# A change to a kernel

A Trainium2 kernel in raw Bass. Each change is traced through the code before it is run; then its result is given, and at the end why.

## The inputs

From the reference program:

~~~python
kernel_name = 'mk_lm_tower_d1_tok_ids256_r4_1c4cf9'
~~~

The reference program's inputs, by name, type and shape:

~~~text
x: int32 [8, 256]
L0_tok_byte_embed: float32 [64, 32]
L0_tok_channel_embed: float32 [4, 32]
L0_tok_start_token: float32 [32]
L0_tok_in_w: float32 [64, 32]
L0_tok_in_b: float32 [64]
L0_tok_conv_w: float32 [6, 64, 64, 3]
L0_tok_conv_b: float32 [6, 64]
L0_tok_pw_w: float32 [6, 64, 64]
L0_tok_pw_b: float32 [6, 64]
L0_tok_out1_w: float32 [64, 64]
L0_tok_out1_b: float32 [64]
L0_tok_out2_w: float32 [64, 64]
L0_tok_out2_b: float32 [64]
L0_attn_Q: float32 [8, 64, 64]
L0_attn_E: float32 [8, 64, 64]
L0_ffn_ln1_w: float32 [64]
L0_ffn_ln2_w: float32 [64]
L0_ffn_wq: float32 [64, 64]
L0_ffn_wk: float32 [32, 64]
L0_ffn_wv: float32 [32, 64]
L0_ffn_wo: float32 [64, 64]
L0_ffn_router_w: float32 [8, 64]
L0_ffn_w1: float32 [8, 170, 64]
L0_ffn_w2: float32 [8, 64, 170]
L0_ffn_w3: float32 [8, 170, 64]
~~~

## The kernel

This version passes the check below. Parts that the changes do not touch are left out, as marked.

~~~python
import concourse.bass as bass
from concourse import mybir
from contextlib import ExitStack
import numpy as np
B, T, C, V, EMB = 8, 256, 64, 64, 32
LAYERS, TAPS, PAD = 6, 3, 64
HEADS = 8
NH, NKV, HD = 4, 2, 16
NE, HID, MAIN = 8, 170, 128
REM = HID - MAIN
PAIRS, TILES, P = 4, 16, 128
RC = 3
# ... lines 13 to 18 left out
ROW_M = 6 * HD
K_ROWS = ROW_M + 3 * NH
ATT_SCALE, FFN_SCALE, HH_SCALE = 64.0, 16.0, 4.0
def tower(nc, x, tcn_w, tcn_b, out2_b, emb, in_b, attn_q, attn_e, qkv_w, wo_t, ln1, ln2, router,
# ... lines 23 to 26 left out
    AX = mybir.AxisListType.X
    NBLK = 3 * LAYERS + LAYERS + 2
    ctx = ExitStack()
    with ctx:
        def sb(name, shape, dt=f32):
            return ctx.enter_context(nc.sbuf_tensor(name, shape, dt))
        def sem(name):
            return ctx.enter_context(nc.semaphore(name))
        banks = ctx.enter_context(nc.psum_tensor("bank", [P, 8, 512], f32))
        bank = [banks[:, i, :] for i in range(8)]
# ... lines 37 to 44 left out
        qkT = early[:, 0:TILES * 6 * P // 2].bitcast(bf16).rearrange("p (g n t) -> p g n t", n=6, t=P)
# ... lines 46 to 66 left out
        L = sb("L", [P, TILES, V])
        h = sb("h", [P, TILES, V])
        cen = sb("cen", [P, 2, 4, V])
        sqr = sb("sqr", [P, 2, 4, V])
        ex = sb("ex", [P, 2, 4, V])
        stat = sb("stat", [P, 16, TILES])
# ... lines 73 to 77 left out
        sTs = sb("sTs", [P, TILES, P], f16)
# ... lines 79 to 92 left out
        xf = sb("xf", [P, TILES, C])
        hx = sb("hx", [P, TILES, C])
# ... lines 95 to 102 left out
        hTs = sb("hTs", [P, TILES, P], f16)
        rope = sb("rope", [P, 4, 96])
        rot = sb("rot", [P, 4, 96])
        qst = sb("qst", [P, 2, 4, 6, 6, HD], bf16)
        qst_row = qst[:, :, :, :, :, :].rearrange("p a b c d e -> p (a b c d e)")
# ... lines 108 to 115 stand in the diff
        yT = sb("yT", [P, 2, T])
        ym = oT[:, :, :, :].rearrange("p a b c -> p (a b c)").rearrange("p (u a n c) -> p u a n c", u=2, a=2, n=NH)
        cenB = qw[:, 0:2, :].rearrange("p a (b v) -> p (a b) v", v=V)
# ... lines 119 to 121 left out
        rw = sb("rw", [P, NE])
        rwh = sb("rwh", [P, 2, NE], f16)
# ... lines 124 to 127 left out
        w2h = sb("w2h", [P, 2, NE, C], f16)
        w2xh = sb("w2xh", [P, 2, NE, C], f16)
        w2in = hTs[:, :, :].rearrange("p a b -> p (a b)").bitcast(f32)
        w2s = w2in[:, 0:NE * C].rearrange("p (e c) -> p e c", c=C)
        w2x = w2in[:, NE * C:2 * NE * C].rearrange("p (e c) -> p e c", c=C)
        x2 = idx[:, :, :].rearrange("p a b -> p (a b)").bitcast(f32).rearrange("p (g c) -> p g c", c=C)
        fTs = onehot[:, :, :].rearrange("p a b -> p (a b)").bitcast(f16).rearrange("p (g c) -> p g c", c=P)
        lg = sb("lg", [P, 4, 4, NE])
        ge = sqr[:, 0, :, :].rearrange("p a (i j) -> p a i j", j=NE)
        gt = sqr[:, 1, :, :].rearrange("p a (i j) -> p a i j", j=NE)
        lowidx = sb("lowidx", [P, NE, NE])
        gate = sb("gate", [P, TILES, NE])
        sil = qT[:, :, 3, :]
        moe = qst[:, :, :, :, :, :].rearrange("p a b c d e -> p (a b c d e)")[:, 0:4 * 2 * NE * C].bitcast(f32) \
            .rearrange("p (k t e c) -> p k t e c", k=NE // 2, t=4, e=2)
        fin = L
        names = ["ld_tok", "ld_emb", "ld_tcn0", "ld_tcn1", "ld_lns", "ld_attn", "ld_ffn", "ld_w1", "ld_w3", "ld_w2", "stored", "wlow_ready", "high_cast", "lns_ready",
# ... lines 145 to 147 left out
                 "var_ready", "rstd_ready", "s_ready", "shl0_ready", "shl_ready", "h_ready", "tr32_ps", "tr16_ps",
                 "sTs_ready", "turned_ready", "carried_ps", "M_ps", "M_ready", "q_ps", "q_ready", "om_ps",
                 "om_ready", "seconds_ready", "o_ps", "o_ready", "o_high", "o_low", "e_ps", "h2_ready", "cen2_ready", "var2_ready", "rstd2_ready", "hr_ready", "hsplit_ready", "rq_ready", "v2_ready", "parts0_ready", "copies0_ready", "parts1_ready", "copies1_ready", "trh_ps", "hTs_ready", "qkv_ps", "rope_ready",
# ... lines 151 to 157 stand in the diff
        QKV_BANK = (3, 3, 7, 1)
        QUERY_BANK = ((2, 3, 2, 3), (3, 0, 1, 3), (3, 0, 3, 0), (0, 1, 0, 1))
# ... lines 160 to 171 stand in the diff
        @block.sync
        def _(sp):
            sp.dma_start(ids[:, 1:T], x[:, 0:T - 1]).then_inc(S["ld_tok"], 16)
# ... lines 175 to 187 left out
            sp.dma_start(b2bc[:, :], out2_b[:, :].to_broadcast([P, V])).then_inc(S["ld_tcn1"], 16)
# ... lines 189 to 199 left out
            for wm, wr, ws, s in ((w1m, w1r, w1s, "ld_w1"), (w3m, w3r, w3s, "ld_w3")):
                for half in range(2):
                    q = slice(64 * half, 64 * half + 64)
                    sp.dma_start(ws[q, 0:NE, :], wm[:, :, :]).then_inc(S[s], 16)
                    sp.dma_start(ws[q, NE:CH - 1, 0:RC * REM],
                                 wr[:, 0:2 * RC, :].rearrange("c (k j) r -> c k (j r)", j=RC)).then_inc(S[s], 16)
                    sp.dma_start(ws[q, CH - 1, 0:2 * REM],
                                 wr[:, 2 * RC:NE, :].rearrange("c j r -> c (j r)")).then_inc(S[s], 16)
            sp.dma_start(w2s[:, :, :], w2m[:, :, :]).then_inc(S["ld_w2"], 16)
            for j in range(RC):
                sp.dma_start(w2x[REM * j:REM * j + REM, j:NE:RC, :], w2r[:, j:NE:RC, :]).then_inc(S["ld_w2"], 16)
            for half in range(2):
# ... lines 212 to 214 left out
                tt = cos_t.rearrange("(a p) c -> p a c", a=2)
                sp.dma_start(cos4[:, 2 * half:2 * half + 2, :], tt).then_inc(S["ld_ffn"], 16)
                tt = sin_t.rearrange("(a p) c -> p a c", a=2)
                sp.dma_start(sin4[:, 2 * half:2 * half + 2, :], tt).then_inc(S["ld_ffn"], 16)
            sp.wait_ge(S["bd_zero"], 3)
            for n_ in range(NH):
# ... lines 221 to 223 left out
            ov = out.rearrange("(hf p) (tt q) c -> q p hf tt c", hf=2, tt=2)
# ... lines 225 to 229 left out
        def _(pool):
            n = [0]
            def link(ins):
                n[0] += 1
                ins.then_inc(S["gchain"], 1)
                pool.wait_ge(S["gchain"], n[0])
# ... lines 236 to 252 left out
            nc.gpsimd.memset(w1s[:, NE:CH, :], 0.0).then_inc(S["memz"], 1)
            nc.gpsimd.memset(w3s[:, NE:CH, :], 0.0).then_inc(S["memz"], 1)
# ... lines 255 to 297 left out
            def split(dst, src, ready):
                link(nc.gpsimd.tensor_copy(dst[:, :, 0, :], src))
                nc.gpsimd.tensor_tensor(dst[:, :, 1, :], src, dst[:, :, 0, :], ALU.subtract).then_inc(S[ready], 1)
# ... lines 301 to 305 left out
            def key_ones(i):
# ... lines 307 to 310 left out
                for kv in range(NKV):
                    nc.gpsimd.tensor_copy(qkT[ROW_M:K_ROWS, g4, NH + kv, :], headsel[ROW_M:K_ROWS, kv:kv + 1].unsqueeze(2)
                                          .to_broadcast([K_ROWS - ROW_M, 4, P])).then_inc(S["ones_ready"], 1)
# ... lines 314 to 321 left out
            def first_h(p):
                g4 = slice(4 * p, 4 * p + 4)
                pool.wait_ge(S["ln_ready"], 1)
                nc.gpsimd.tensor_tensor(h[:, g4, :], L[:, g4, :], stat[:, 1, g4].unsqueeze(2)
                                        .to_broadcast([P, 4, V]), ALU.subtract).then_inc(S["h_ready"], 1)
# ... lines 327 to 337 left out
            def third_root(p):
                inverse_root(8, 7, p, "ss_ready", "r2_ready")
# ... lines 340 to 344 left out
            def head_sum(b):
# ... lines 346 to 349 left out
                nc.gpsimd.tensor_tensor(x2[:, 2 * b:2 * b + 2, :], m[:, :, 0, :], xf[:, 2 * b:2 * b + 2, :],
                                        ALU.add).then_inc(S["x2_ready"], 1)
                pool.wait_ge(S["x2_ready"], b + 1)
            def both_rows(p):
                g4 = slice(4 * p, 4 * p + 4)
                nc.gpsimd.tensor_tensor(hx[:, g4, :], h[:, g4, :], x2[:, g4, :], ALU.add).then_inc(S["hx_ready"], 1)
                pool.wait_ge(S["hx_ready"], p + 1)
            def low_part(u):
                n_, i = u // CH, u % CH
                pool.wait_ge(S["hi_ready"], u + 1)
                if n_:
                    pool.wait_ge(S["w2_ps"], 16 * (n_ - 1) + 4 * FREED[i] + 4)
# ... lines 362 to 368 left out
            def last_rotary():
# ... lines 370 to 378 left out
                nc.gpsimd.tensor_scalar(vaug[:, TILES - 4:TILES, :, 0:HD],
                                        rq[:, :, 96:128].rearrange("p a (n e) -> p a n e", e=HD), 1.0 / FFN_SCALE,
                                        None, ALU.mult).then_inc(S["v2_ready"], 1)
# ... lines 382 to 405 left out
            def pair_copies(p):
                d_ = qst[:, p % 2, :, :, :, :]
                q_, k_ = slice(0, 4), slice(4, 6)
                for i, (heads, dst, src) in enumerate(((q_, 1, 0), (q_, 2, 0), (q_, 4, 3), (k_, 3, 0), (k_, 5, 0),
                                                       (k_, 4, 1))):
                    nc.gpsimd.tensor_copy(d_[:, :, heads, dst, :], d_[:, :, heads, src, :]) \
# ... lines 412 to 418 left out
            for g in range(TILES):
# ... lines 420 to 451 left out
            low_rows(TILES - 1)
# ... lines 453 to 463 left out
            for b in range(3, B):
                if b in RMS_ROWS:
                    third_split(RMS_ROWS[b])
                if b in RMS_SQUARE and b < B - 1:
                    third_root(RMS_SQUARE[b])
# ... lines 469 to 485 stand in the diff
        @block.scalar
        def _(act):
            def conv_gelu(l, s):
# ... lines 489 to 515 left out
            def high_parts(l):
                if l == 0:
                    act.wait_ge(S["ld_lns"], 64)
                    nc.scalar.mul(lns[:, :], lns[:, :], FFN_SCALE).then_inc(S["lns_ready"], 1)
# ... lines 520 to 527 left out
                elif l == 3:
                    act.wait_ge(S["ld_w2"], 64)
                    for dst, src in ((w2h, w2s), (w2xh, w2x)):
                        nc.scalar.mul(dst[:, 0, :, :], src, FFN_SCALE).then_inc(S["high_cast"], 1)
# ... lines 532 to 553 left out
            def turned_rows(p):
                act.wait_ge(S["tr32_ps"], p + 1)
                nc.scalar.copy(sTd[:, p, :], bank[0][:, :]).then_inc(S["turned_ready"], 1)
# ... lines 557 to 570 left out
            def q_out(p, a):
# ... lines 572 to 576 left out
                nc.scalar.mul(qT[:, p % 2, a, :], bank[QUERY_BANK[p][a]][:, :], 1.0 / ATT_SCALE) \
                    .then_inc(S["q_ready"], 1)
# ... lines 579 to 597 left out
            def first_copies():
                d_ = qst[:, 0, :, :, :, :]
                q_, k_ = slice(0, 4), slice(4, 6)
                for heads, dst, src, parts in ((q_, 1, 0, 1), (q_, 2, 0, 1), (k_, 3, 0, 1), (k_, 5, 0, 1), (q_, 4, 3, 2),
# ... lines 602 to 604 left out
                    nc.scalar.copy(d_[:, :, heads, dst, :], d_[:, :, heads, src, :]).then_inc(S["copies0_ready"], 1)
# ... lines 606 to 614 left out
            for g in range(TILES):
# ... lines 616 to 641 left out
                if g == 3:
                    act.wait_ge(S["lsum_ready"], PAIRS)
                    nc.scalar.activation(stat[:, 1, :], stat[:, 0, :], ACT.Ln).then_inc(S["ln_ready"], 1)
                if g >= TILES - 2:
                    stacked(2 * (g - TILES + 2))
                    stacked(2 * (g - TILES + 2) + 1)
                if g == 12:
                    first_seconds()
                    nc.scalar.activation(warm[:, :], vcol[:, :], ACT.Exp)
            def probs(b, u):
# ... lines 652 to 654 left out
                nc.scalar.activation(pT[:, b % 2, u, :], bank[5 + (3 * b + u) % 2][:, :],
                                     ACT.Exp).then_inc(S["exp2_ready"], 1)
# ... lines 657 to 659 left out
                    act.wait_ge(S["wo_ps"], b - 1)
                nc.scalar.copy(yT[:, b % 2, :], bank[7][:, 0:T]).then_inc(S["yT_ready"], 1)
            def f_rows(p, b_):
# ... lines 663 to 672 stand in the diff
                    .then_inc(S["rq_ready"], 1)
            def second_copies():
                d_ = qst[:, 1, :, :, :, :]
                q_, k_ = slice(0, 4), slice(4, 6)
                for heads, dst, src, parts in ((q_, 1, 0, 1), (q_, 2, 0, 1), (k_, 3, 0, 1), (k_, 5, 0, 1), (q_, 4, 3, 3),
                                               (k_, 4, 1, 4)):
                    act.wait_ge(S["parts1_ready"], parts)
                    nc.scalar.copy(d_[:, :, heads, dst, :], d_[:, :, heads, src, :]).then_inc(S["copies1_ready"], 1)
            def last_copies(first, last):
                d_ = qst[:, 1, :, :, :, :]
                q_, k_ = slice(0, 4), slice(4, 6)
                for heads, dst, src, parts in ((q_, 1, 0, 1), (q_, 2, 0, 1), (k_, 3, 0, 1), (k_, 5, 0, 1), (q_, 4, 3, 3),
                                               (k_, 4, 1, 4))[first:last]:
                    act.wait_ge(S["parts3_ready"], parts)
                    nc.scalar.copy(d_[:, :, heads, dst, :], d_[:, :, heads, src, :]).then_inc(S["copies3_ready"], 1)
            def max_out(b):
                act.wait_ge(S["nmT_ps"], b + 1)
                src = bank[0][ROW_M:K_ROWS, 0:P].bitcast(bf16).rearrange("p (a t) -> p a t", a=2).unsqueeze(2) \
                    .to_broadcast([K_ROWS - ROW_M, 2, 2, P])
                for odd in range(2):
                    r = nc.scalar.mul(qkT[ROW_M:K_ROWS, 2 * b:2 * b + 2, odd:NH:2, :], src,
                                      headsel[ROW_M:K_ROWS, 2 + odd:3 + odd])
                r.then_inc(S["nmT_ready"], 1)
            h_rows(2)
            second_copies()
            max_out(0)
# ... lines 699 to 704 stand in the diff
                    stacked(STACK_B[b, 0])
                if b == 6:
                    f_rows(0, 1)
                for u in range(3):
# ... lines 709 to 712 left out
                        stacked(5)
                    if u == 2 and (b, 1) in STACK_B:
                        stacked(STACK_B[b, 1])
# ... lines 716 to 723 stand in the diff
                    max_out(b + 1)
            probs(B - 1, 0)
# ... lines 726 to 733 stand in the diff
                if n_:
                    act.wait_ge(S["w2_ps"], 16 * (n_ - 1) + 4 * FREED[i] + 4)
                nc.scalar.copy(hhx[:, i, 0, :], hh[:, u % RING, :]).then_inc(S["hi_ready"], 1)
# ... lines 737 to 749 stand in the diff
                nc.scalar.activation(sil[:, u % 2, :], bank[A_BANK[u % 2]][:, :], ACT.Silu,
                                     scale=1.0 / FFN_SCALE).then_inc(S["sil_ready"], 1)
                if u:
# ... lines 753 to 755 left out
        def _(dve):
            n = [0]
            def link(ins):
                n[0] += 1
                ins.then_inc(S["vchain"], 1)
                dve.wait_ge(S["vchain"], n[0])
# ... lines 762 to 769 left out
            link(V_.tensor_scalar(embc[0:EMB, :, :], embp[0:EMB, 0:V].unsqueeze(1).to_broadcast([EMB, 2, V]),
                                  embp[0:EMB, 2 * V:2 * V + 1], None, ALU.add))
            link(V_.tensor_copy(inw2[:, :, :], embp[:, V:2 * V].unsqueeze(1).to_broadcast([EMB + 1, 2, C])))
            V_.tensor_tensor(startc[0:EMB, :], embp[0:EMB, 2 * V + 1:2 * V + 2], embp[0:EMB, 2 * V:2 * V + 1],
                             ALU.add).then_inc(S["embc_ready"], 1)
            dve.wait_ge(S["table_ps"], 1)
            link(V_.tensor_copy(table[0:64, 0:64], bank[4][0:64, 0:64]))
            link(V_.tensor_copy(Xp[:, :, PAD:PAD + 1], bank[4][:, 64:65].unsqueeze(1).to_broadcast([P, 4, 1])))
# ... lines 778 to 784 left out
            def residual(l, s):
# ... lines 786 to 788 left out
                V_.tensor_tensor(x_, x_, hid2[:, 2 * s:2 * s + 2, :], ALU.add).then_inc(S["x_ready"], 1)
            def last_residual(p):
# ... lines 791 to 793 left out
                V_.tensor_tensor(Xp[:, p, PAD:PAD + T], Xp[:, p, PAD:PAD + T], hid2[:, p, :], ALU.add) \
                    .then_inc(S["x_ready"], 1)
            def split16(hi, lo, src, scale, scratch):
                link(V_.tensor_scalar(scratch, src, scale, None, ALU.mult))
                link(V_.tensor_copy(hi, scratch))
                link(V_.tensor_tensor(lo, scratch, hi, ALU.subtract))
            def low(hi_, lo_, src, scale):
                return V_.scalar_tensor_tensor(lo_, src, scale, hi_, ALU.mult, ALU.subtract)
            def attention_low():
                dve.wait_ge(S["high_cast"], 2)
                link(low(qwh[:, 0, :, :], qwh[:, 1, :, :], qw[:, :, :], ATT_SCALE))
                low(ewx[:, 0, :, :], ewx[:, 1, :, :], ew[:, :, :], ATT_SCALE).then_inc(S["wts_ready"], 1)
                dve.wait_ge(S["wts_ready"], 1)
            def up_low(i):
                dve.wait_ge(S["lns_ready"], 1)
                dve.wait_ge(S["high_cast"], 3 + i)
                dst, src = ((w1h, w1s), (w3h, w3s))[i]
                low(dst[:, 0, :, :], dst[:, 1, :, :], src[:, :, :], lns[:, 1:2]).then_inc(S["wlow_ready"], 1)
                dve.wait_ge(S["wlow_ready"], i + 1)
            def down_low():
                for i, (dst, src) in enumerate(((w2h, w2s), (w2xh, w2x))):
                    dve.wait_ge(S["high_cast"], 5 + i)
                    low(dst[:, 0, :, :], dst[:, 1, :, :], src, FFN_SCALE).then_inc(S["w2_cast"], 1)
                dve.wait_ge(S["w2_cast"], 2)
            def router_low():
                dve.wait_ge(S["high_cast"], 8)
                link(low(qkvh[:, 0, :], qkvh[:, 1, :], qkvw[:, :], lns[:, 0:1]))
                low(rwh[:, 0, :], rwh[:, 1, :], rw[:, :], lns[:, 1:2]).then_inc(S["wts_ready"], 1)
# ... lines 822 to 881 left out
            def ln2_a(p):
# ... lines 883 to 885 left out
                V_.tensor_tensor(h[:, g4, :], h[:, g4, :], bank[2][:, 0:256].rearrange("p (a c) -> p a c", a=4),
                                 ALU.add).then_inc(S["h2_ready"], 1)
# ... lines 888 to 914 left out
            def qkv_rows(p):
                src = bank[QKV_BANK[p]][:, :].rearrange("p (a c) -> p a c", a=4)
# ... lines 917 to 927 left out
            def rotary_sums(p):
                src, qk = qkv_rows(p)
# ... lines 930 to 933 left out
                V_.tensor_tensor(rope[:, :, :], qk, rot[:, :, :], ALU.add).then_inc(S["v_ready"], 1)
# ... lines 935 to 974 left out
            for g in range(TILES):
# ... lines 976 to 1009 left out
                    exact_parts()
                if g == 15:
                    rotary(1)
# ... lines 1013 to 1025 stand in the diff
                link(V_.tensor_copy(d_[:, :, :, 0], src))
                link(V_.tensor_tensor(r_, src, d_[:, :, :, 0], ALU.subtract))
                link(V_.tensor_copy(d_[:, :, :, 1], r_))
                V_.tensor_tensor(d_[:, :, :, 2], r_, d_[:, :, :, 1], ALU.subtract).then_inc(S["nms_ready"], 1)
            def shares(b):
# ... lines 1031 to 1033 left out
                for half, b_ in enumerate((2, 7)):
                    heads = slice(2 * half, 2 * half + 2)
                    tiles = bank[b_][:, 0:NWO].rearrange("p (a x) -> p a x", a=2)
                    r_ = rec[:, 2 * b:2 * b + 2, heads]
                    link(V_.reciprocal(r_, tiles[:, :, 2 * C:WOH]))
                    V_.tensor_tensor(ym[:, b % 2, :, heads, :], tiles[:, :, 0:2 * C].rearrange("p a (n c) -> p a n c", n=2),
                                     r_.unsqueeze(3).to_broadcast([P, 2, 2, C]), ALU.mult) \
                        .then_inc(S["ym_ready"], 1)
# ... lines 1042 to 1049 stand in the diff
                g4 = slice(4 * p, 4 * p + 4)
                dve.wait_ge(S["r2_ready"], p + 1)
                if p >= 2:
                    dve.wait_ge(S["fsplit_ready"], p - 1)
                V_.tensor_tensor(s2[:, p % 2, :, :], x2[:, g4, :], bc4(stat[:, 8, g4]), ALU.mult) \
                    .then_inc(S["fs_ready"], 1)
            def b8(ap):
                return ap.unsqueeze(2).to_broadcast([P, 4, NE])
            def router_rows(p, b_):
                dve.wait_ge(S["trf_ps"], p + 1)
                V_.tensor_copy(fTs[:, 4 * p:4 * p + 4, :].rearrange("p a b -> p (a b)"),
                               bank[b_][:, 0:256].bitcast(f16)).then_inc(S["fTs_ready"], 1)
            def router_in(p):
                g4 = slice(4 * p, 4 * p + 4)
                dve.wait_ge(S["rt_ps"], p + 1)
                l_ = lg[:, p, :, :]
                b_, c_ = ROUTE_BANK[p]
# ... lines 1067 to 1082 stand in the diff
                g4 = slice(4 * p, 4 * p + 4)
                link(V_.tensor_tensor(geP, geP, gt[:, :, :, :], ALU.max))
                link(V_.tensor_reduce(gate[:, g4, :], geP, AX, ALU.add))
            def gates(p):
                g4 = slice(4 * p, 4 * p + 4)
                link(V_.scalar_tensor_tensor(gate[:, g4, :], gate[:, g4, :], 1.5, lP, ALU.is_lt, ALU.mult))
                link(V_.tensor_reduce(sumP, lP, AX, ALU.add))
                link(V_.tensor_reduce(stat[:, 9, g4], gate[:, g4, :], AX, ALU.add))
                link(V_.scalar_tensor_tensor(stat[:, 9, g4], sumP, 1e-9, stat[:, 9, g4], ALU.mult, ALU.add))
                link(V_.reciprocal(recP, stat[:, 9, g4]))
                V_.scalar_tensor_tensor(gate[:, g4, :], gate[:, g4, :], 1.0 / (HH_SCALE * FFN_SCALE),
                                        b8(recP), ALU.mult, ALU.mult) \
                    .then_inc(S["gate_ready"], 1)
                dve.wait_ge(S["gate_ready"], p + 1)
# ... lines 1097 to 1109 left out
            for b in range(1, B):
                if b + 1 < B:
                    row_max(b + 1)
                if b in RMS_ROWS:
# ... lines 1114 to 1122 stand in the diff
                    second_rows(3)
                if b in RMS_SQUARE:
                    rms_square(RMS_SQUARE[b])
            def weights_of(n_, k, tt):
                return gate[:, 4 * n_ + tt.start:4 * n_ + tt.stop, 2 * k:2 * k + 2].unsqueeze(3) \
                    .to_broadcast([P, tt.stop - tt.start, 2, C])
            def downs(b_, tt):
                return bank[b_][:, :].rearrange("p (t e c) -> p t e c", t=4, e=2)[:, tt, :, :]
            def mix(n_, k, b_, tt=slice(0, 4)):
                if n_:
                    dve.wait_ge(S["sum_ps"], 2 * (n_ - 1) + k // 2 + 1)
# ... lines 1134 to 1143 stand in the diff
            def result(n_):
                g4 = slice(4 * n_, 4 * n_ + 4)
                dve.wait_ge(S["hx_ready"], n_ + 1)
                dve.wait_ge(S["sum_ps"], 2 * n_ + 2)
                V_.tensor_tensor(fin[:, g4, :], bank[SUM_BANK][:, 0:256].rearrange("p (t c) -> p t c", c=C),
                                 hx[:, g4, :], ALU.add).then_inc(S["fin_ready"], 2)
            def last_odd():
                d_ = downs(DOWN_BANK[1], slice(0, 4))
                dve.wait_ge(S["w2_ps"], 16 * PAIRS - 8)
                V_.tensor_tensor(d_, d_, weights_of(PAIRS - 1, 1, slice(0, 4)), ALU.mult).then_inc(S["odd_mixed"], 1)
            def last_rows_in():
                d_, g4 = downs(DOWN_BANK[1], slice(0, 4)), slice(TILES - 4, TILES)
                dve.wait_ge(S["odd_mixed"], 1)
                dve.wait_ge(S["mix_ready"], 2 * PAIRS - 1)
                link(V_.tensor_tensor(d_, d_, moe[:, 0, :, :, :], ALU.add))
                dve.wait_ge(S["hx_ready"], PAIRS)
                link(V_.tensor_tensor(fin[:, g4, :], d_[:, :, 0, :], hx[:, g4, :], ALU.add))
                V_.tensor_tensor(fin[:, g4, :], d_[:, :, 1, :], fin[:, g4, :], ALU.add).then_inc(S["last_acc"], 4)
            def add_expert(k, e, t_, b_):
                g, n_ = TILES - 4 + t_, 2 * k + e
                return V_.scalar_tensor_tensor(fin[:, g, :], downs(b_, slice(t_, t_ + 1))[:, 0, e, :],
                                               gate[:, g, n_:n_ + 1], fin[:, g, :], ALU.mult, ALU.add)
            def last_even():
                dve.wait_ge(S["w2_ps"], 16 * PAIRS - 4)
                dve.wait_ge(S["last_acc"], 4)
                for e in range(2):
                    for t_ in range(4):
                        if e:
                            dve.wait_ge(S["last_acc"], 5 + t_)
                        add_expert(2, e, t_, DOWN_BANK[0]).then_inc(S["last_acc"], 1)
            def last_result(i):
                first, second = 2 * i, 2 * i + 1
                dve.wait_ge(S["w2_ps"], 16 * PAIRS - 2 + 2 * i)
                dve.wait_ge(S["last_acc"], 12)
                add_expert(3, 0, first, LAST_BANK[i]).then_inc(S["last_odd"], 1)
                add_expert(3, 0, second, LAST_BANK[i]).then_inc(S["last_odd"], 1)
                dve.wait_ge(S["last_odd"], 3 * i + 1)
                add_expert(3, 1, first, LAST_BANK[i]).then_inc(S["last_odd"], 1)
                dve.wait_ge(S["last_odd"], 3 * i + 3)
                add_expert(3, 1, second, LAST_BANK[i]).then_inc(S["fin_ready"], 1)
            for u in range(PAIRS * CH):
# ... lines 1185 to 1187 left out
                dve.wait_ge(S["sil_ready"], u + 1)
                dve.wait_ge(S["b_ps"], u + 1)
                if u >= RING:
                    dve.wait_ge(S["lo_ready"], u - RING + 1)
                V_.scalar_tensor_tensor(hh[:, u % RING, :], bank[B_BANK[u % 2]][:, :], HH_SCALE / FFN_SCALE,
# ... lines 1193 to 1223 stand in the diff
            last_result(0)
            last_result(1)
        @block.tensor
        def _(pe):
            def mm(out_, l_, r_, a, z, skip=False):
                return nc.tensor.matmul(out_, l_, r_, start=a, stop=z, skip_group_check=skip)
            pads = Xp[:, :, 0:PAD].bitcast(bf16)
            def keep_busy(n_, b_):
                for _i in range(n_):
                    mm(bank[b_][:, :].rearrange("p (a t) -> p a t", a=4), pads[:, 0, :], pads, True, True)
# ... lines 1234 to 1250 left out
            def conv(l, s):
# ... lines 1252 to 1256 left out
                for k in range(TAPS):
                    at = PAD - (TAPS - 1 - k) * 2 ** l
                    w, a, z = (TAPS + 1) * l + k, k == 0, k == TAPS - 1
                    for rows_, b_ in ((lo_, 2 * s), (hi_, 2 * s + 1)):
                        for cols_, t_ in ((lo_, 2 * s), (hi_, 2 * s + 1)):
                            r = mm(bank[b_][cols_, 0:T], Wq[rows_, w, :], Xp[rows_, t_, at:at + T], a, z, True)
                r.then_inc(S["conv_ps"], 1)
            def pointwise(l, s):
# ... lines 1265 to 1267 left out
                for rows_, b_ in ((lo_, 4 + 2 * s), (hi_, 5 + 2 * s)):
                    for cols_, t_ in ((lo_, 2 * s), (hi_, 2 * s + 1)):
                        r = mm(bank[b_][cols_, 0:T], Wq[rows_, (TAPS + 1) * l + TAPS, :], hid1[rows_, t_, :], True, True, True)
# ... lines 1271 to 1278 left out
            def logits(p):
                pe.wait_ge(S["out_gelu"], p + 1)
                for tt in range(2):
                    r = mm(bank[4 + p][:, P * tt:P * tt + P], hid1[:, p, P * tt:P * tt + P], Wb[:, 1, :],
# ... lines 1283 to 1306 left out
            def prep(p):
# ... lines 1308 to 1311 left out
                else:
                    pe.wait_ge(S["turned_ready"], p)
                    pe.wait_ge(S["q_ready"], 4 * p)
# ... lines 1315 to 1324 left out
            def outer_sums(p):
                pe.wait_ge(S["sTs_ready"], p + 1)
                if p == 1:
                    pe.wait_ge(S["q_ready"], 7)
                if p == 3:
                    pe.wait_ge(S["q_ready"], 16)
# ... lines 1331 to 1340 left out
            def query(p, a):
# ... lines 1342 to 1345 left out
                if p == 0 and a >= 2:
                    pe.wait_ge(S["q_ready"], a - 1)
                if p in (1, 2):
                    if a == 1:
                        pe.wait_ge(S["turned_ready"], p + 1)
                    elif a == 3 and p == 1:
                        pe.wait_ge(S["q_ready"], 4 * p + 1)
                    elif a != 2 or p == 2:
                        pe.wait_ge(S["q_ready"], 4 * p + max(a - 1, 0))
                if p == 3:
                    if a == 0:
                        pe.wait_ge(S["turned_ready"], 4)
                    elif a >= 2:
                        pe.wait_ge(S["q_ready"], 4 * p + a - 1)
# ... lines 1360 to 1363 left out
            def omega(g):
                p = g // 4
                pe.wait_ge(S["q_ready"], 4 * p + 4)
                pe.wait_ge(S["turned_ready"], p + 1)
# ... lines 1368 to 1377 left out
            def carried(g, phase):
# ... lines 1379 to 1387 left out
                for x, rows_ in enumerate((lo_, hi_)):
# ... lines 1389 to 1392 left out
                    first = phase == 0
# ... lines 1394 to 1410 left out
            def project(g):
                pe.wait_ge(S["o_low"], g + 1)
                if g == 0:
                    pe.wait_ge(S["q_ready"], 3)
# ... lines 1415 to 1421 left out
            def rows(p):
# ... lines 1423 to 1425 left out
                b_ = bank[QKV_BANK[p]]
# ... lines 1427 to 1439 left out
            def stack(g):
# ... lines 1441 to 1452 left out
                if g < 2:
                    pe.wait_ge(S["q_ready"], TILES)
# ... lines 1455 to 1463 left out
            def scores_for_max(b, u):
                pe.wait_ge(S["stk_ready"], 2 * b + (1 if u == 0 else 2))
                U = 3 * b + u
                if U == 0:
                    pe.wait_ge(S["consts"], 11)
                    pe.wait_ge(S["om_ready"], TILES)
# ... lines 1470 to 1496 left out
            def scores_shifted(b, u):
                pe.wait_ge(S["nmT_ready"], b + 1)
                U = 3 * b + u
                if U == 0:
                    pe.wait_ge(S["ones_ready"], 8)
                    pe.wait_ge(S["om_ready"], TILES)
                if U == 1:
                    pe.wait_ge(S["o_ready"], TILES)
# ... lines 1505 to 1551 left out
            def f_transposed(p, b_):
                pe.wait_ge(S["fsplit_ready"], p + 1)
                if p == 0:
                    pe.wait_ge(S["stk_ready"], TILES)
                elif p == 1:
                    pe.wait_ge(S["rexp_in"], 1)
                elif p == 2:
                    pe.wait_ge(S["ym_ready"], TILES)
                else:
                    pe.wait_ge(S["rexp_in"], 3)
# ... lines 1562 to 1671 left out
            def down(n_, k, t_):
                v = 4 * n_ + k
                pe.wait_ge(S["lo_ready"], CH * n_ + FILLED[k])
                if v == 0:
                    pe.wait_ge(S["w2_cast"], 2)
                if v >= 2:
                    pe.wait_ge(S["added" if k % 2 else "mix_ready"], v // 2)
                if v == 0:
                    pe.wait_ge(S["exp2_ready"], 3 * B)
                if v == 1:
                    pe.wait_ge(S["rexp_in"], 2)
                c = slice(P * t_, P * t_ + P)
                b_ = bank[DOWN_BANK[k % 2]]
                parts = ((0, 0), (0, 1), (1, 0))
                groups = {}
                for e in (2 * k, 2 * k + 1):
                    groups.setdefault(e // RC, []).append(e)
                for j, es in groups.items():
                    o = b_[:, P * t_ + C * (es[0] % 2):P * t_ + C * (es[-1] % 2) + C]
                    for n, (x_, w_) in enumerate(parts):
                        mm(o, hhx[:, PLACE[NE + j], x_, c],
                           w2xh[:, w_, es[0]:es[-1] + 1, :].rearrange("p e c -> p (e c)"), n == 0, False)
                    for e in es:
                        o = b_[:, P * t_ + C * (e % 2):P * t_ + C * (e % 2) + C]
                        for n, (x_, w_) in enumerate(parts):
                            r = mm(o, hhx[:, PLACE[e], x_, c], w2h[:, w_, e, :], False, e == es[-1] and n == 2)
                r.then_inc(S["w2_ps"], 1)
            def last_high():
                pe.wait_ge(S["hi_ready"], PAIRS * CH)
                pe.wait_ge(S["sil_ready"], PAIRS * CH)
                pe.wait_ge(S["gate_ready"], PAIRS)
                for t_ in range(4):
                    c, o = slice(P * t_, P * t_ + P), bank[LAST_BANK[t_ // 2]][:, P * t_:P * t_ + P]
                    for w_ in range(2):
                        mm(o, hhx[:, PLACE[NE + 2], 0, c], w2xh[:, w_, NE - 2:NE, :].rearrange("p e c -> p (e c)"),
                           t_ % 2 == 0 and w_ == 0, False)
                        for e in range(2):
                            mm(o[:, C * e:C * e + C], hhx[:, PLACE[NE - 2 + e], 0, c], w2h[:, w_, NE - 2 + e, :], False,
                               False)
            def last_low(t_):
                pe.wait_ge(S["lo_ready"], PAIRS * CH)
                c, o = slice(P * t_, P * t_ + P), bank[LAST_BANK[t_ // 2]][:, P * t_:P * t_ + P]
                mm(o, hhx[:, PLACE[NE + 2], 1, c], w2xh[:, 0, NE - 2:NE, :].rearrange("p e c -> p (e c)"), False, False)
                for e in range(2):
                    r = mm(o[:, C * e:C * e + C], hhx[:, PLACE[NE - 2 + e], 1, c], w2h[:, 0, NE - 2 + e, :], False,
                           t_ % 2 == 1 and e == 1)
                r.then_inc(S["w2_ps"], 1)
            def sum_up(n_, k):
                if n_ < 2 and k == 0:
                    pe.wait_ge(S["rexp_in"], 3 + n_)
                if n_ and k == 0:
                    pe.wait_ge(S["fin_ready"], 2 * n_)
                pe.wait_ge(S["added"], 2 * n_ + k // 2 + 1)
                for e in range(2):
                    r = mm(bank[SUM_BANK][:, 0:4 * C].rearrange("p (t c) -> p t c", c=C), identf[:, :],
                           moe[:, k, :, e, :],
                           k == 0 and e == 0, k == 2 and e == 1)
                r.then_inc(S["sum_ps"], 1)
            for u in range(PAIRS * CH):
# ... lines 1731 to 1734 left out
                for w_, banks_, read, done in ((w1h, A_BANK, "sil_ready", "a_ps"), (w3h, B_BANK, "hh_ready", "b_ps")):
# ... lines 1736 to 1747 left out
                if u == 1:
                    out_rows(B - 1)
                if u == 10:
# ... lines 1751 to 1785 stand in the diff
            down(PAIRS - 1, 2, 3)
            last_high()
            for t_ in range(4):
                last_low(t_)
def kernel(**inputs):
# ... lines 1791 to 1797 left out
        return _np.concatenate(xs, axis=1)
# ... lines 1799 to 1808 left out
    scale = _np.repeat(_np.array([0.25] * NH + [1.0] * NKV, _np.float32), HD)[None] / FFN_SCALE
    cos_t = (_np.tile(_np.cos(ang), (1, NH + NKV)) * scale).astype(_np.float32)
    sin_t = (_np.tile(_np.sin(ang) * sign, (1, NH + NKV)) * scale).astype(_np.float32)
# ... lines 1812 to 1834 left out
~~~

## The check

Each version is built for the chip and then run in the instruction-level simulator with its race detector on. The run must end, and the outputs must be finite and agree with the reference within bounds. A version can fail by a data race, a semaphore race, a deadlock, NaN or inf, wrong values, a read of memory that it has not written, or a refusal by the build. The simulator fills memory that was never written with NaN and refuses most reads of bytes that still belong to an earlier tile.

## Change 1, to the kernel above

~~~diff
--- before.py
+++ after.py
@@ -108,8 +108,6 @@
         selb = qst_row[0:B, 0:4 * P].rearrange("p (a c) -> p a c", c=P)
         idsb = qst_row[0:B, 4 * P:4 * P + T]
         vaug = sb("vaug", [P, TILES, NKV, 32])
-        nmx = sb("nmx", [P, TILES, NH])
-        nmr = sb("nmr", [P, 2, 2, NH])
         nms = ex[:, 0, :, :].rearrange("p a b -> p (a b)").bitcast(bf16).rearrange("p (x a c) -> p x a c", x=2, a=2)
         pT = qT[:, :, 0:3, :]
         rec = sb("rec", [P, TILES, NH])
@@ -151,7 +149,7 @@
                  "parts2_ready", "parts3_ready", "copies3_ready", "v_ready", "split_ready", "stk_ps", "stk_ready", "p1_ps", "max_ready", "nms_ready",
                  "nmT_ps", "nmT_ready", "p2_ps", "exp2_ready", "y_ps", "yT_ready", "wo_ps", "x2_ready", "ym_ready",
                  "ss_ready", "r2_ready", "fs_ready", "fsplit_ready", "trf_ps", "fTs_ready", "rt_ps", "rexp_in",
-                 "rexp_ready", "gate_ready", "a_ps", "b_ps", "sil_ready", "hh_ready", "w2_ps", "mix_ready",
+                 "rexp_ready", "tanh_ready", "eighth_ready", "squared", "gate_ready", "a_ps", "b_ps", "sil_ready", "hh_ready", "w2_ps", "mix_ready",
                  "sum_ps", "added", "odd_mixed", "last_acc", "last_odd", "fin_ready", "wts_ready", "w1cast", "w2_scaled", "w2_cast", "hx_ready", "hi_ready", "lo_ready",
                  "wt_zero_low", "wt_zero_high"]
         S = {n: sem(n) for n in names}
@@ -160,12 +158,16 @@
         STACK_B = {(1, 0): 6, (1, 1): 7, (2, 1): 8, (2, 2): 9, (3, 0): 10, (3, 1): 11, (4, 1): 12, (4, 2): 13,
                    (5, 0): 14, (5, 1): 15}
         RMS_SQUARE, RMS_ROWS = {4: 0, 5: 1, 7: 2}, {5: 0, 6: 1, 8: 2}
-        GATE_STEPS = ((3, 4, 6), (14, 15, 16), (25, 26, 27), (30, 31, 34))
+        GATE_STEPS = ((4, 5, 6, 7), (9, 14, 15, 18), (23, 25, 26, 29), (33, 34, 36, 37))
         ROUTE_BANK = ((1, 0), (1, 0), (2, 256), (2, 288))
         A_BANK, B_BANK, DOWN_BANK, SUM_BANK, LAST_BANK = (0, 4), (3, 5), (6, 1), 2, (0, 7)
         geP = bank[7][:, 0:256].rearrange("p (a i j) -> p a i j", a=4, j=NE)
         lP = bank[7][:, 256:288].rearrange("p (a e) -> p a e", a=4)
         sumP, recP = bank[7][:, 288:292], bank[7][:, 292:296]
+        restP = bank[7][:, 296:360].rearrange("p (x a e) -> p x a e", x=2, a=4)
+        nmxP = bank[0][:, 256:272].rearrange("p (x a n) -> p x a n", x=2, a=2)
+        nmrP = bank[0][:, 272:288].rearrange("p (x a n) -> p x a n", x=2, a=2)
+        ROUTES = (slice(0, 2), slice(2, 3), slice(3, 4))
         def stack_bank(g):
             return g % 2 if g < 4 else 1
         block = ctx.enter_context(nc.Block())
@@ -469,17 +471,16 @@
                 head_sum(b - 1)
                 if b % 2 == 0:
                     both_rows(b // 2 - 1)
+            third_root(2)
             for u in range(PAIRS * CH):
                 low_part(u)
-                if u == 4:
-                    third_root(2)
-                if u == 7:
+                if u == 6:
                     third_split(2)
-                if u == 10:
+                if u == 8:
                     head_sum(B - 1)
                 if u == 13:
                     third_root(3)
-                if u == 16:
+                if u == 17:
                     third_split(3)
                 if u == 24:
                     both_rows(3)
@@ -663,10 +664,17 @@
                 act.wait_ge(S["trf_ps"], p + 1)
                 nc.scalar.copy(fTs[:, 4 * p:4 * p + 4, :].rearrange("p a b -> p (a b)"),
                                bank[b_][:, 0:256].bitcast(f16)).then_inc(S["fTs_ready"], 1)
-            def router_exp(p):
-                act.wait_ge(S["rexp_in"], p + 1)
-                nc.scalar.activation(lg[:, p, :, :], lg[:, p, :, :], ACT.Exp, scale=1.0 / FFN_SCALE) \
-                    .then_inc(S["rexp_ready"], 1)
+            def router_tanh(i):
+                l_ = lg[:, ROUTES[i], :, :]
+                act.wait_ge(S["rexp_in"], ROUTES[i].stop)
+                nc.scalar.activation(l_, l_, ACT.Tanh, scale=1.0 / (16 * FFN_SCALE)).then_inc(S["tanh_ready"], 1)
+            def router_squares(i):
+                l_ = lg[:, ROUTES[i], :, :]
+                act.wait_ge(S["eighth_ready"], i + 1)
+                for k in range(2):
+                    nc.scalar.activation(l_, l_, ACT.Square).then_inc(S["squared"], 1)
+                    act.wait_ge(S["squared"], 2 * i + k + 1)
+                nc.scalar.activation(l_, l_, ACT.Square).then_inc(S["rexp_ready"], 1)
             def last_pair_rows():
                 act.wait_ge(S["qkv_ps"], PAIRS)
                 nc.scalar.copy(rq[:, :, :].rearrange("p a c -> p (a c)"), bank[QKV_BANK[3]][:, :]) \
@@ -699,6 +707,8 @@
             for b in range(B - 1):
                 if b >= 1:
                     y_rows(b - 1)
+                if b == 4:
+                    last_copies(2, 4)
                 if b == 2:
                     h_rows(3)
                 if (b, 0) in STACK_B:
@@ -716,8 +726,10 @@
                     probs(b, u)
                     if u == 0 and b == 2:
                         last_pair_rows()
-                    if u < 2 and b == 4:
-                        last_copies(3 * u, 3 * u + 3)
+                    if u == 1 and b == 3:
+                        last_copies(0, 2)
+                    if u == 0 and b == 4:
+                        last_copies(4, 6)
                 if (b, 2) in STACK_B:
                     stacked(STACK_B[b, 2])
                 if b < B - 2:
@@ -726,8 +738,6 @@
             y_rows(B - 2)
             probs(B - 1, 1)
             probs(B - 1, 2)
-            router_exp(0)
-            router_exp(1)
             def high_part(u):
                 n_, i = u // CH, u % CH
                 act.wait_ge(S["hh_ready"], u + 1)
@@ -737,13 +747,21 @@
             for u in range(PAIRS * CH):
                 if u == 1:
                     y_rows(B - 1)
+                    router_tanh(0)
+                if u == 3:
+                    router_squares(0)
                 if u == 11:
                     f_rows(2, SUM_BANK)
+                if u == 14:
+                    router_tanh(1)
                 if u == 21:
+                    router_squares(1)
+                if u == 25:
                     f_rows(3, SUM_BANK)
-                if u == 24:
-                    router_exp(2)
-                    router_exp(3)
+                if u == 28:
+                    router_tanh(2)
+                if u == 32:
+                    router_squares(2)
                 act.wait_ge(S["a_ps"], u + 1)
                 if u >= 2:
                     act.wait_ge(S["hh_ready"], u - 1)
@@ -1013,13 +1031,16 @@
                     second_rows(2)
             def third_max(b, u):
                 dve.wait_ge(S["p1_ps"], 3 * b + u + 1)
-                g, h0, nh = (2 * b, 0, 4) if u == 0 else (2 * b + 1, 2 * (u - 1), 2)
-                V_.tensor_reduce(nmx[:, g, h0:h0 + nh],
+                if b == 0 and u == 0:
+                    dve.wait_ge(S["turned_ready"], PAIRS)
+                    dve.wait_ge(S["q_ready"], TILES)
+                a, h0, nh = (0, 0, 4) if u == 0 else (1, 2 * (u - 1), 2)
+                V_.tensor_reduce(nmxP[:, b % 2, a, h0:h0 + nh],
                                  bank[4 - (3 * b + u) % 2][:, :].rearrange("p (n s) -> p n s", n=nh),
                                  AX, ALU.max, negate=True).then_inc(S["max_ready"], 1)
             def max_split(b):
                 dve.wait_ge(S["max_ready"], 3 * b + 3)
-                src, r_ = nmx[:, 2 * b:2 * b + 2, :], nmr[:, b % 2, :, :]
+                src, r_ = nmxP[:, b % 2, :, :], nmrP[:, b % 2, :, :]
                 d_ = nms[:, b % 2, :, ROW_M:K_ROWS].rearrange("p a (n k) -> p a n k", k=3)
                 if b >= 2:
                     dve.wait_ge(S["nmT_ps"], b - 1)
@@ -1042,8 +1063,8 @@
             def rms_square(p):
                 g4 = slice(4 * p, 4 * p + 4)
                 dve.wait_ge(S["x2_ready"], 2 * p + 2)
-                link(V_.tensor_tensor(sqr[:, p % 2, :, :], x2[:, g4, :], x2[:, g4, :], ALU.mult))
-                link(V_.tensor_reduce(stat[:, 10, g4], sqr[:, p % 2, :, :], AX, ALU.add))
+                link(V_.tensor_tensor(sqr[:, 0, :, :], x2[:, g4, :], x2[:, g4, :], ALU.mult))
+                link(V_.tensor_reduce(stat[:, 10, g4], sqr[:, 0, :, :], AX, ALU.add))
                 V_.tensor_scalar(stat[:, 7, g4], stat[:, 10, g4], 1.0 / C, 1e-6, ALU.mult, ALU.add) \
                     .then_inc(S["ss_ready"], 1)
             def rms_rows(p):
@@ -1067,16 +1088,27 @@
                 ps = bank[b_][:, c_:c_ + 4 * NE].rearrange("p (a e) -> p a e", a=4)
                 link(V_.tensor_reduce(stat[:, 10, g4], ps, AX, ALU.max))
                 V_.tensor_tensor(l_, ps, b8(stat[:, 10, g4]), ALU.subtract).then_inc(S["rexp_in"], 1)
+            def eighth_root(i):
+                dve.wait_ge(S["tanh_ready"], i + 1)
+                l_ = lg[:, ROUTES[i], :, :]
+                rest = restP[:, 0:ROUTES[i].stop - ROUTES[i].start, :, :]
+                link(V_.tensor_scalar(rest, l_, -1.0, 1.0, ALU.mult, ALU.add))
+                link(V_.reciprocal(rest, rest))
+                V_.scalar_tensor_tensor(l_, l_, 1.0, rest, ALU.add, ALU.mult).then_inc(S["eighth_ready"], 1)
+            def both_ways(p):
+                e_i = lg[:, p, :, :].unsqueeze(3).to_broadcast([P, 4, NE, NE])
+                return lP.unsqueeze(2).to_broadcast([P, 4, NE, NE]), e_i
             def ranks(p):
-                dve.wait_ge(S["rexp_ready"], p + 1)
+                dve.wait_ge(S["rexp_ready"], max(p, 1))
                 if p == 0:
                     dve.wait_ge(S["yT_ready"], B)
                     dve.wait_ge(S["ym_ready"], TILES)
-                e_i = lg[:, p, :, :].unsqueeze(3).to_broadcast([P, 4, NE, NE])
-                e_j = lP.unsqueeze(2).to_broadcast([P, 4, NE, NE])
-                low = lowidx[:, :, :].unsqueeze(1).to_broadcast([P, 4, NE, NE])
+                e_j, e_i = both_ways(p)
                 link(V_.tensor_copy(lP, lg[:, p, :, :]))
                 link(V_.tensor_tensor(gt[:, :, :, :], e_j, e_i, ALU.is_gt))
+            def ranks_even(p):
+                e_j, e_i = both_ways(p)
+                low = lowidx[:, :, :].unsqueeze(1).to_broadcast([P, 4, NE, NE])
                 link(V_.tensor_tensor(geP, e_j, e_i, ALU.is_ge))
                 link(V_.tensor_tensor(geP, geP, low, ALU.mult))
             def ranks_end(p):
@@ -1114,9 +1146,10 @@
                     rms_rows(RMS_ROWS[b])
                 if b == 7:
                     router_rows(1, 1)
-                    router_in(1)
                 if b >= 1:
                     shares(b - 1)
+                if b == 7:
+                    router_in(1)
                 if b == 6:
                     router_in(0)
                 if b == 1:
@@ -1134,10 +1167,12 @@
                 dve.wait_ge(S["w2_ps"], 16 * n_ + 4 * k + tt.stop)
                 V_.tensor_tensor(moe[:, k, tt, :, :], downs(b_, tt), weights_of(n_, k, tt), ALU.mult) \
                     .then_inc(S["mix_ready"], 1)
-            def mix_add(n_, k):
+            def weigh_odd(n_, k):
                 tt, b_ = slice(0, 4), DOWN_BANK[1]
                 dve.wait_ge(S["w2_ps"], 16 * n_ + 4 * k + 4)
                 link(V_.tensor_tensor(downs(b_, tt), downs(b_, tt), weights_of(n_, k, tt), ALU.mult))
+            def add_odd(n_, k):
+                tt, b_ = slice(0, 4), DOWN_BANK[1]
                 dve.wait_ge(S["mix_ready"], 2 * n_ + k // 2 + 1)
                 V_.tensor_tensor(moe[:, k - 1, :, :, :], downs(b_, tt), moe[:, k - 1, :, :, :], ALU.add) \
                     .then_inc(S["added"], 1)
@@ -1193,31 +1228,44 @@
                                         sil[:, u % 2, :], ALU.mult, ALU.mult).then_inc(S["hh_ready"], 1)
                 if u == 2:
                     shares(B - 1)
-                if n_ and i == 1:
+                if n_ and i == 0:
+                    add_odd(n_ - 1, 1)
+                if n_ and i == 2:
                     mix(n_ - 1, 2, DOWN_BANK[0])
-                if n_ and i == 4:
-                    mix_add(n_ - 1, 3)
-                if n_ and i == 8:
+                if n_ and i == 5:
+                    weigh_odd(n_ - 1, 3)
+                if n_ and i == 6:
+                    add_odd(n_ - 1, 3)
+                if n_ and i == 9:
                     result(n_ - 1)
-                if i == 7:
+                if i == (8 if n_ < PAIRS - 1 else 7):
                     mix(n_, 0, DOWN_BANK[0])
                 if i == 10 and n_ < PAIRS - 1:
-                    mix_add(n_, 1)
-                if u == 7:
+                    weigh_odd(n_, 1)
+                if u == 3:
                     rms_rows(2)
                 if u == 12:
+                    rms_square(3)
+                if u == 13:
                     router_in(2)
-                    rms_square(3)
-                if u == 16:
+                if u == 1:
+                    eighth_root(0)
+                if u == 17:
                     rms_rows(3)
-                if u == 22:
+                if u == 19:
+                    eighth_root(1)
+                if u == 27:
                     router_in(3)
-                for p_, (first, second, third) in enumerate(GATE_STEPS):
+                if u == 30:
+                    eighth_root(2)
+                for p_, (first, second, third, fourth) in enumerate(GATE_STEPS):
                     if u == first:
                         ranks(p_)
                     if u == second:
+                        ranks_even(p_)
+                    if u == third:
                         ranks_end(p_)
-                    if u == third:
+                    if u == fourth:
                         gates(p_)
             last_rows_in()
             last_even()
@@ -1751,35 +1799,33 @@
                     f_transposed(2, SUM_BANK)
                 if u == 12:
                     routed(2, SUM_BANK)
-                if u == 20:
+                if u == 24:
                     f_transposed(3, SUM_BANK)
-                if u == 22:
+                if u == 26:
                     routed(3, SUM_BANK)
-                if n_ and i == 0:
-                    down(n_ - 1, 2, 2)
-                    down(n_ - 1, 2, 3)
-                if n_ and i == 2:
-                    down(n_ - 1, 3, 0)
-                    down(n_ - 1, 3, 1)
+                if n_ and i in (0, 1):
+                    down(n_ - 1, 2, 2 * i)
+                    down(n_ - 1, 2, 2 * i + 1)
+                if n_ and i in (3, 4):
+                    down(n_ - 1, 3, 2 * i - 6)
+                    down(n_ - 1, 3, 2 * i - 5)
+                if n_ and i == 5:
                     sum_up(n_ - 1, 0)
-                if n_ and i == 3:
-                    down(n_ - 1, 3, 2)
-                    down(n_ - 1, 3, 3)
+                if n_ and i == 8:
+                    sum_up(n_ - 1, 2)
                 if i == 5:
                     down(n_, 0, 0)
                     down(n_, 0, 1)
                 if i == 6:
                     down(n_, 0, 2)
                     down(n_, 0, 3)
-                    if n_:
-                        sum_up(n_ - 1, 2)
                 if i == 8:
                     down(n_, 1, 0)
                     down(n_, 1, 1)
                 if i == 9:
                     down(n_, 1, 2)
                     down(n_, 1, 3)
-                if i == 10:
+                if i == 10 and n_ == PAIRS - 1:
                     down(n_, 2, 0)
                     down(n_, 2, 1)
             down(PAIRS - 1, 2, 2)
~~~

### Trace

1. The hunks in order.
   - `nmx` and `nmr` leave SBUF.
   - Semaphores `tanh_ready`, `eighth_ready` and `squared` are added.
   - `GATE_STEPS` gets four entries per pair. `restP` is placed in bank 7, columns 296:360. `nmxP` and `nmrP` are placed in bank 0, columns 256:288. `ROUTES` is added.
   - Pool: `third_root(2)`, `third_split` and `head_sum(7)` move.
   - ACT: `router_exp` becomes `router_tanh` plus three squares, and `last_copies` is cut in three.
   - DVE: `third_max` and `max_split` use bank 0, and `rms_square` uses `sqr[:, 0]`. `eighth_root` and `ranks_even` are added, and `mix_add` is split. `router_in(1)` moves behind `shares(6)`.
   - PE: `down`, `sum_up`, `f_transposed(3)` and `routed(3)` move.

2. Is the new exponential right? With l = 16y, scale 1/(16·16) gives t = tanh(y/16). (1+t)/(1−t) = exp(y/8), and three squarings give exp(y). Since y ≤ 0, 1−t lies in [1,2), so the reciprocal is finite. y = 0 gives exactly 1. Values are sound.

3. Semaphores of that chain. `squared` is waited at 1,2 then 3,4 then 5,6, each after its own ACT increment. `eighth_ready` is 1,2,3. `rexp_ready` is waited at max(p,1), which is 1,1,2,3, and `ROUTES` covers pairs 0–1, 2, 3 in that order. Every count matches.

4. Can the router chain deadlock? CH = 8+3 = 11, so u runs 0..43.
   - Route 0: ACT tanh u=1, DVE root u=1, ACT squares u=3, `ranks(0)` u=4.
   - Route 1: `router_in(2)` u=13, tanh 14, root 19, squares 21, ranks 23.
   - Route 2: `router_in(3)` 27, tanh 28, root 30, squares 32, ranks 33.
   DVE at u=1 waits for a tanh that precedes ACT's Silu(1), and Silu(1) also precedes hh(1), so no cycle forms.

5. Gates against mixes: gates at 7, 18, 29, 37; `mix(n,0)` at 8, 19, 30, 40. Each gate precedes its use.

6. Down schedule, middle block n=1.
   - PE i=0,1 runs `down(0,2)`; DVE i=2 runs `mix(0,2)`, which waits w2_ps 12.
   - `add_odd(0,1)` at i=0 gives added=1. `down(0,3)` at i=3,4 waits added ≥ 1; 2·3−6=0 and 2·4−6=2 give tiles 0..3.
   - `weigh_odd` at i=5 waits 16, `add_odd` at i=6 gives added=2, and `sum_up(0,2)` at i=8 waits 2. `result(0)` at i=9 waits sum_ps 2.
   - `down(1,1)` at i=8 waits added ≥ 2, given at i=6.
   The last block keeps `down(3,2)` at i=10 and the tail. `FREED` and `FILLED` are left out, so they are not judged.

7. Pool moves. `head_sum(7)` at u=8 feeds `rms_square(3)` at 12, then `third_root(3)` at 13, `rms_rows(3)` at 17 and `third_split(3)` at 17. `third_root(2)` before the loop feeds `rms_rows(2)` at u=3, whose `fs_ready` serves `third_split(2)` at u=6. PE `f_transposed(3)` at 24 follows all of these. No cycle.

8. Could `rms_square(3)` at u=12 hurt `gt`, live from 9 to 15 for pair 1? `gt` is `sqr[:, 1]`, the square is now in `sqr[:, 0]`, and `geP` is PSUM. Disjoint.

9. Operands. `third_max` reads PSUM and writes PSUM fp32. In `max_split`, `src` and then `r_` are the only PSUM inputs, beside `d_` in SBUF. `eighth_root` pairs SBUF `l_` with PSUM `rest`. VectorE therefore never takes two PSUM tensors here. `restP[:, 0:1]` and `lg[:, 2:3]` agree in shape.

10. Who else is in bank 7 when `eighth_root(0)` writes 296:360? ACT's `y_rows(B - 1)` precedes `router_tanh(0)`, so its read is ordered. That same `yT_ready` increment lets PE's `out_rows(B - 1)` proceed, and `shares` reads its result from bank 7, columns 0:NWO. The DVE root waits only for `tanh_ready`. `shares(B - 1)`, with its consumer side, comes later at u=2. `ranks(0)` still waits for `ym_ready` TILES, but the root comes three turns earlier. No printed line orders PE's write to bank 7 against DVE's write and reads there. The Trainium skill's PSUM page says a TensorE write with a VectorE access in one bank and quadrant collides even at disjoint columns, and tells authors to guard by bank.

11. Bank 0, steady state. ACT `max_out(b)` reads `bank[0][ROW_M:K_ROWS, 0:P]`, partitions 96..107. DVE `third_max(b+1, u)` writes `nmxP` on all 128 partitions after only `p1_ps`. Does anything hold it until `nmT_ready` b+1? None of the printed DVE lines does; `max_split` waits for `nmT_ps` b−1 only, and only from b=2. Columns 0:128 and 256:288 are disjoint, but the bank and quadrant 3 are shared. `scores_for_max` shows no such wait in its printed part.

12. Bank 0 at the start. `stack_bank(2)` is 0. A stacked tile is six heads of 128 bf16, 1536 bytes, if it is laid out as `qkT` suggests. That covers columns 0:384, which includes 256:288. The new wait in `third_max(0,0)` names `turned_ready` 4 and `q_ready` 16, not `stk_ready` 3. `scores_for_max(0,0)` waits for `stk_ready` 1 only, while ACT reads tile 2 in `stacked(2)` at g=15. `om_ready` TILES might order this, but its producer is left out. The overlap remains open.

13. `last_copies` slices 0:2, 2:4, 4:6 cover all six in order, before `stacked(12)` at b=4. Pair 1's last tile was stacked at b=1, so `qst[:, 1]` is free. This closes.

14. Weighing: arithmetic, counts and schedules hold. The weak points are the new PSUM residents: `restP` beside the last wo output in bank 7, and `nmxP` beside `max_out` and perhaps `stacked(2)` in bank 0. Each lacks a printed ordering line. The forecast is a race or bank conflict. Left-out PE waits could still let it through.

Verdict before the run: it fails with a data race (chance of passing: 42 in 100).

### Result

The version failed with a data race.

~~~text
PsumBankConflict: PSUM bank conflict (core 0): DVE WRITE(bank) and the earlier Activation READ(bank) both use PSUM bank 0, partitions 0-31, and nothing orders them: the earlier instruction is Activation instruction #123 and engine DVE is only synchronized with Activation instructions through #120.
Prior Instruction I-966 : ACT TensorCopy wait:S[stk_ps]>=3 out=[dt.bfloat16@early_set+1536:[[12288, 96], [1, 768]]] in=[dt.bfloat16@bank_set:[[8192, 96], [1, 768]]]  update:S[stk_ready]++1
Current Instruction I-1754 : DVE TensorReduce wait:S[q_ready]>=16 out=[dt.float32@bank_set+256:[[4096, 128], [1, 4]]] in=[dt.float32@bank_set+2048:[[4096, 128], [128, 4], [1, 128]]] op=AluOpType.max axis=AxisListType.X negate=True  update:S[max_ready]++1
~~~

## Why change 1 failed

Another version passed the same check. Against the failing version:

~~~diff
--- before.py
+++ after.py
@@ -108,6 +108,8 @@
         selb = qst_row[0:B, 0:4 * P].rearrange("p (a c) -> p a c", c=P)
         idsb = qst_row[0:B, 4 * P:4 * P + T]
         vaug = sb("vaug", [P, TILES, NKV, 32])
+        nmx = sb("nmx", [P, TILES, NH])
+        nmr = sb("nmr", [P, 2, 2, NH])
         nms = ex[:, 0, :, :].rearrange("p a b -> p (a b)").bitcast(bf16).rearrange("p (x a c) -> p x a c", x=2, a=2)
         pT = qT[:, :, 0:3, :]
         rec = sb("rec", [P, TILES, NH])
@@ -165,8 +167,6 @@
         lP = bank[7][:, 256:288].rearrange("p (a e) -> p a e", a=4)
         sumP, recP = bank[7][:, 288:292], bank[7][:, 292:296]
         restP = bank[7][:, 296:360].rearrange("p (x a e) -> p x a e", x=2, a=4)
-        nmxP = bank[0][:, 256:272].rearrange("p (x a n) -> p x a n", x=2, a=2)
-        nmrP = bank[0][:, 272:288].rearrange("p (x a n) -> p x a n", x=2, a=2)
         ROUTES = (slice(0, 2), slice(2, 3), slice(3, 4))
         def stack_bank(g):
             return g % 2 if g < 4 else 1
@@ -1031,16 +1031,13 @@
                     second_rows(2)
             def third_max(b, u):
                 dve.wait_ge(S["p1_ps"], 3 * b + u + 1)
-                if b == 0 and u == 0:
-                    dve.wait_ge(S["turned_ready"], PAIRS)
-                    dve.wait_ge(S["q_ready"], TILES)
-                a, h0, nh = (0, 0, 4) if u == 0 else (1, 2 * (u - 1), 2)
-                V_.tensor_reduce(nmxP[:, b % 2, a, h0:h0 + nh],
+                g, h0, nh = (2 * b, 0, 4) if u == 0 else (2 * b + 1, 2 * (u - 1), 2)
+                V_.tensor_reduce(nmx[:, g, h0:h0 + nh],
                                  bank[4 - (3 * b + u) % 2][:, :].rearrange("p (n s) -> p n s", n=nh),
                                  AX, ALU.max, negate=True).then_inc(S["max_ready"], 1)
             def max_split(b):
                 dve.wait_ge(S["max_ready"], 3 * b + 3)
-                src, r_ = nmxP[:, b % 2, :, :], nmrP[:, b % 2, :, :]
+                src, r_ = nmx[:, 2 * b:2 * b + 2, :], nmr[:, b % 2, :, :]
                 d_ = nms[:, b % 2, :, ROW_M:K_ROWS].rearrange("p a (n k) -> p a n k", k=3)
                 if b >= 2:
                     dve.wait_ge(S["nmT_ps"], b - 1)
@@ -1248,7 +1245,7 @@
                     rms_square(3)
                 if u == 13:
                     router_in(2)
-                if u == 1:
+                if u == 2:
                     eighth_root(0)
                 if u == 17:
                     rms_rows(3)
~~~

`third_max(0, 0)` writes `nmxP[:, 0, 0, 0:4]`, four fp32 at `bank_set+256`, in bank 0 on all 128 partitions (I-1754). ACT's copy I-966 waits `stk_ps` >= 3, so it is `stacked(2)`. It reads bank 0, since `stack_bank(2)` is 2 % 2 = 0: 768 bf16, or 1536 bytes, fp32 columns 0 to 383, on 96 partitions. The new write lands inside those bytes.

The added waits name `turned_ready` 4 and `q_ready` 16, which cover other users of the bank, not `stk_ready` 3. The scores wait for `stk_ready` 1 only at `u == 0`. DVE is synchronized with ACT only through #120, while the read is #123. The tensor reduced sits in bank 4; only the destination is at fault.

The repair removes `nmxP` and `nmrP`, restores `nmx` and `nmr` in SBUF, and sends the reduce to `nmx[:, g, h0:h0 + nh]`. No DVE maximum then touches bank 0, and the two waits go with it. That cures the race.

A chip would be harmed if the two overlap: the Trainium skill's PSUM page says a ScalarE read with a VectorE write on one bank and quadrant raises `PSUM_COLLISION` and mostly spoils the read, while a write that collides only with a read was measured to land intact. An early write could also overwrite tile 2's data before the copy (not run).

The trace in hindsight. The forecast was right. Step 12 decided it: bank 0, columns 0:384 against 256:288, `stk_ready` 1 where 3 was needed, with the right ACT reader. It left the overlap open because the producer of `om_ready` is left out; the message settles that, as DVE was synchronized only through #120. Step 11's conflict with `max_out` is not named by the message; it rests partly on left-out PE waits, and the passing version lacks the `nmxP` write. Step 10's second suspect, `eighth_root(0)` at `u == 1` against the last output in bank 7, was not reached. The passing version moves it to `u == 2`, after `shares(B - 1)` on DVE, so that exposure is likely gone there. Step 6 leaves `FREED` and `FILLED` unjudged.

To carry over. When scratch moves from SBUF into an unused corner of a PSUM bank, list every engine that still reads or writes that bank and quadrant, disjoint columns included. Check that each new write's waits cover the last of those accesses before it by count, here `stk_ready` 3 for `third_max(0, 0)`, and that the accesses after it are ordered too.
